# A change to a kernel

A Trainium2 kernel in Tile. Each change is traced through the code before it is run; then its result is given, and at the end why.

## The inputs

From the reference program:

~~~python
kernel_name = 'mk_flamingo_gated_d2_seqx_r4_4bfe82'
~~~

The reference program's inputs, by name, type and shape:

~~~text
x: float32 [4, 1024, 256]
ctx_1024: float32 [4, 77, 256]
mask_BxS2_bf0: bool [4, 77]
g_xattn: float32 [2]
g_ffn: float32 [2]
L0_xattn_Wq_c: float32 [256, 256]
L0_xattn_bq_c: float32 [256]
L0_xattn_Wk_s: float32 [256, 256]
L0_xattn_bk_s: float32 [256]
L0_xattn_Wv_s: float32 [256, 256]
L0_xattn_bv_s: float32 [256]
L0_xattn_Wq_s: float32 [256, 256]
L0_xattn_bq_s: float32 [256]
L0_xattn_Wk_c: float32 [256, 256]
L0_xattn_bk_c: float32 [256]
L0_xattn_Wv_c: float32 [256, 256]
L0_xattn_bv_c: float32 [256]
L0_xattn_Wg: float32 [256, 512]
L0_xattn_bg: float32 [256]
L0_ffn_Wr: float32 [256, 8]
L0_ffn_Wi: float32 [8, 256, 256]
L0_ffn_Wo: float32 [8, 256, 256]
L1_xattn_W: float32 [256, 256]
L1_xattn_b: float32 [256]
L1_ffn_w1_w: float32 [1024, 256]
L1_ffn_w1_s: float32 [1024]
L1_ffn_w2_w: float32 [1024, 256]
L1_ffn_w2_s: float32 [1024]
L1_ffn_h1_w: float32 [1024, 1024]
L1_ffn_h1_s: float32 [1024]
L1_ffn_h2_w: float32 [1024, 1024]
L1_ffn_h2_s: float32 [1024]
L1_ffn_w3_w: float32 [256, 1024]
L1_ffn_w3_s: float32 [256]
~~~

## The kernel

This version passes the check below. Lines that stand in the diff are not repeated here, as marked.

~~~python
from contextlib import ExitStack
import concourse.bass as bass
import concourse.tile as tile
from concourse import mybir
# ... lines 5 to 10 stand in the diff
AX = mybir.AxisListType
P = 128
NB, S, D = 4, 1024, 256
L = 77
NL = NB * L
E = 8
HID = 1024
DK = D // P
HK = HID // P
T4 = 4
TOK = T4 * P
NBLK = NB * S // TOK
PER_B = S // TOK
EPS = 1e-5
BIASES = ["L0_xattn_bk_s", "L0_xattn_bv_s", "L0_xattn_bq_s", "L0_xattn_bv_c", "L0_xattn_bq_c",
          "L0_xattn_bk_c", "L1_xattn_b"]
SCALES = ["L1_ffn_w1_s", "L1_ffn_w2_s", "L1_ffn_h1_s", "L1_ffn_h2_s"]
COL = {n: DK * i for i, n in enumerate(BIASES)}
COL |= {n: DK * len(BIASES) + HK * i for i, n in enumerate(SCALES)}
NCOL = DK * len(BIASES) + HK * len(SCALES)
@with_exitstack
# ... lines 32 to 54 stand in the diff
        return vecs[:, COL[name] + i : COL[name] + i + 1]
    x = [const.tile([P, T4, D], F32, tag=f"x{i}", name=f"x{i}") for i in range(NBLK)]
    def load_x(i):
# ... lines 58 to 128 stand in the diff
    load_x(1)
    wqT = square("Wq_sT")
# ... lines 131 to 156 stand in the diff
            pp = ps(f"p_{name}_{j}")[:, :NL]
            mm(pp, [(w[:, k, j * P : (j + 1) * P], src[:, k, :]) for k in range(DK)])
            if bias is None:
                nc.scalar.copy(o[:, j, :], pp)
            elif relu:
                nc.vector.tensor_scalar(o[:, j, :], pp, col(bias, j), 0.0, ALU.add, ALU.max)
# ... lines 163 to 295 stand in the diff
            m = new(f"{tag}m", 1)
            nc.vector.tensor_reduce(m, v, AX.X, ALU.max)
            eq = new(f"{tag}e")
            nc.vector.tensor_tensor(eq, v, wide(m), ALU.is_equal)
            nc.vector.tensor_tensor(
                eq, eq, rank.unsqueeze(1).to_broadcast([P, T4, E]), ALU.mult
            )
            nc.vector.tensor_reduce(m, eq, AX.X, ALU.max)
            nc.vector.tensor_tensor(eq, eq, wide(m), ALU.is_equal)
            return eq
        lg, mx = new("lg"), new("lm", 1)
        nc.vector.tensor_reduce(mx, pl, AX.X, ALU.max)
        nc.vector.tensor_tensor(lg, pl, wide(mx), ALU.subtract)
        one = first_of(lg, "f1")
        rest = new("rest")
        nc.vector.scalar_tensor_tensor(rest, one, -3.0e38, lg, ALU.mult, ALU.add)
        two = first_of(rest, "f2")
        w, sm, rc = new("w"), new("ws", 1), new("wr", 1)
        nc.scalar.activation(w, lg, AF.Exp)
        nc.vector.tensor_reduce(sm, w, AX.X, ALU.add)
        nc.vector.reciprocal(rc, sm)
        nc.vector.tensor_tensor(one, one, two, ALU.add)
        nc.vector.tensor_tensor(w, w, one, ALU.mult)
        nc.vector.tensor_tensor(w, w, wide(rc), ALU.mult)
        state["b", i] = xnT, w
    def b_back(i):
        xnT, w = state.pop(("b", i))
# ... lines 323 to 399 stand in the diff
            expert_weights(e)
        if b + 1 < NB:
            a_front(b + 1)
# ... lines 403 to 431 stand in the diff
    pos = (np.arange(S, dtype=f) + f(0.5)) * f(L / S) - f(0.5)
    pos = np.clip(pos, f(0.0), f(L - 1))
    lo = np.floor(pos).astype(np.int32)
    hi = np.minimum(lo + 1, L - 1)
    w = (pos - lo.astype(f)).astype(f)
    m = np.zeros((L, S), f)
    np.add.at(m, (lo, np.arange(S)), f(1.0) - w)
    np.add.at(m, (hi, np.arange(S)), w)
    return m
def kernel(**inputs):
    import numpy as np
    import concourse.bacc as bacc
    from concourse.bass_utils import run_bass_kernel_spmd
    v = {k: np.asarray(i) for k, i in inputs.items()}
    def columns(name):
        return v[name].reshape(-1, P).T
    arrays = {
        "x": v["x"].reshape(NB * S, D),
# ... lines 450 to 455 stand in the diff
        "interp": _interp_matrix(),
        "Wk_sT": v["L0_xattn_Wk_s"].T,
        "Wq_c": v["L0_xattn_Wq_c"],
        "Wq_sT": v["L0_xattn_Wq_s"].T,
        "Wk_c": v["L0_xattn_Wk_c"],
        "Wv_sT": v["L0_xattn_Wv_s"].T,
        "Wv_cT": v["L0_xattn_Wv_c"].T,
        "WgT": v["L0_xattn_Wg"].T,
        "L0_ffn_WiT": v["L0_ffn_Wi"].transpose(0, 2, 1),
        "L1_xattn_WT": v["L1_xattn_W"].T,
    }
    for n in ("L0_xattn_bv_s", "L0_xattn_bv_c", "L0_xattn_bg", "L0_ffn_Wr", "L0_ffn_Wo",
              "L1_ffn_w3_s"):
        arrays[n] = v[n]
    for n in ("w1_w", "w2_w", "h1_w", "h2_w", "w3_w"):
        arrays[f"L1_ffn_{n}T"] = v[f"L1_ffn_{n}"].T
    nc = bacc.Bacc("TRN2", target_bir_lowering=False, num_devices=1)
    fed, aps = {}, {}
    for name, arr in arrays.items():
        arr = np.ascontiguousarray(arr)
        fed[f"in_{name}"] = arr
        aps[name] = nc.dram_tensor(
            f"in_{name}", arr.shape, mybir.dt.from_np(arr.dtype), kind="ExternalInput"
        ).ap()
    o = nc.dram_tensor("out_x", (NB * S, D), F32, kind="ExternalOutput").ap()
    with tile.TileContext(nc) as tc:
        flamingo(tc, aps, o)
    r = run_bass_kernel_spmd(nc, [fed], core_ids=[0])
    return r.results[0]["out_x"].reshape(NB, S, D)
~~~

## The check

Each version is built for the chip and then run in the instruction-level simulator with its race detector on. The run must end, and the outputs must be finite and agree with the reference within bounds. A version can fail by a data race, a semaphore race, a deadlock, NaN or inf, wrong values, a read of memory that it has not written, or a refusal by the build. The simulator fills memory that was never written with NaN and refuses most reads of bytes that still belong to an earlier tile. Tile gives a tile its slot at its first write; tiles of one tag take their slots in the order in which the code first writes them, while other ready work may be reordered; a deadlock over slots is found when the kernel is built.

## Change 1, to the kernel above

~~~diff
--- before.py
+++ after.py
@@ -5,6 +5,8 @@
 from concourse._compat import with_exitstack
 from concourse.masks import make_identity
 F32 = mybir.dt.float32
+F32R = mybir.dt.float32r
+I32 = mybir.dt.int32
 U8 = mybir.dt.uint8
 AF = mybir.ActivationFunctionType
 ALU = mybir.AluOpType
@@ -32,23 +34,28 @@
 def flamingo(ctx: ExitStack, tc: tile.TileContext, a: dict, out: bass.AP):
     nc = tc.nc
     const = ctx.enter_context(tc.tile_pool(name="const", bufs=1))
-    ln = ctx.enter_context(tc.tile_pool(name="ln", bufs=4))
     small = ctx.enter_context(tc.tile_pool(name="small", bufs=4))
-    hp = ctx.enter_context(tc.tile_pool(name="hp", bufs=2))
     psum = ctx.enter_context(tc.tile_pool(name="psum", bufs=8, space=bass.MemoryType.PSUM))
     def ps(name):
         return psum.tile([P, 512], F32, tag="ps", name=name)
     def mm(o, pairs):
         for i, (lhsT, rhs) in enumerate(pairs):
             nc.tensor.matmul(o, lhsT=lhsT, rhs=rhs, start=i == 0, stop=i == len(pairs) - 1)
+    def mm3(o, pairs):
+        mm(o, [p for (lh, ll), (rh, rl) in pairs for p in ((lh, rh), (lh, rl), (ll, rh))])
+    def parts(pool, shape, tag, name, bufs=None):
+        kw = {} if bufs is None else {"bufs": bufs}
+        return tuple(
+            pool.tile(shape, F32R, tag=f"{tag}{s}", name=f"{name}{s}", **kw) for s in "hl"
+        )
+    def both(pair, f):
+        return tuple(f(t) for t in pair)
     def over_free(v, n):
         return v.rearrange("(o d) -> o d", o=1).broadcast_to([n, v.shape[0]])
     def rows(t):
         return t.rearrange("(k p) o -> p k o", p=P)
     ident = const.tile([P, P], F32, name="ident")
     make_identity(nc, ident)
-    eps = const.tile([P, 1], F32, name="eps")
-    nc.gpsimd.memset(eps, EPS)
     vecs = const.tile([P, NCOL], F32, name="vecs")
     nc.sync.dma_start(out=vecs, in_=a["vecs"])
     def col(name, i):
@@ -58,71 +65,99 @@
         nc.sync.dma_start(
             out=x[i], in_=a["x"][i * TOK : (i + 1) * TOK].rearrange("(t p) d -> p t d", p=P)
         )
-    def layernorm(i, what):
+    def layernorm(ln, i, what, whole=False, rows_of=None):
         name = f"{what}_{i}"
         st = small.tile([P, T4, 6], F32, tag="st", name=f"st_{name}")
         mv = small.tile([P, T4, 2], F32, tag="mv", name=f"mv_{name}")
         for t in range(T4):
             nc.vector.bn_stats(out=st[:, t, :], in_=x[i][:, t, :])
             nc.vector.bn_aggr(out=mv[:, t, :], in_=st[:, t, :])
-        sd = small.tile([P, T4], F32, tag="sd", name=f"sd_{name}")
-        nc.scalar.activation(sd, mv[:, :, 1], AF.Sqrt, bias=eps)
         rs = small.tile([P, T4], F32, tag="rs", name=f"rs_{name}")
-        nc.vector.reciprocal(rs, sd)
-        xn = ln.tile([P, T4, D], F32, tag="xn", name=f"xn_{name}")
+        nc.gpsimd.tensor_scalar(rs, mv[:, :, 1], EPS, -0.5, ALU.add, ALU.pow)
+        if rows_of:
+            xn = rows_of.tile([P, T4, D], F32, tag="xn", name=f"xn_{name}", bufs=4)
+            xn = [xn[:, t, :] for t in range(T4)]
+        else:
+            xn = [ln.tile([P, D], F32, tag="xn", name=f"xn_{name}_{t}", bufs=2) for t in range(T4)]
         for t in range(T4):
             nc.vector.tensor_scalar(
-                xn[:, t, :], x[i][:, t, :], mv[:, t, 0:1], rs[:, t : t + 1],
+                xn[t], x[i][:, t, :], mv[:, t, 0:1], rs[:, t : t + 1],
                 ALU.subtract, ALU.mult,
             )
-        xnT = ln.tile([P, DK, TOK], F32, tag="xnT", name=f"xnT_{name}", bufs=3)
+        if whole:
+            xnT = ln.tile([P, DK, TOK], F32, tag="xnTh", name=f"xnT_{name}")
+        else:
+            xnT = parts(ln, [P, DK, TOK], "xnT", f"xnT_{name}")
         for k in range(DK):
             pt = ps(f"pt_{name}_{k}")
             for t in range(T4):
                 nc.tensor.transpose(
-                    pt[:, t * P : (t + 1) * P], xn[:, t, k * P : (k + 1) * P], ident
+                    pt[:, t * P : (t + 1) * P], xn[t][:, k * P : (k + 1) * P], ident
                 )
-            nc.scalar.copy(xnT[:, k, :], pt)
+            if whole:
+                nc.scalar.copy(xnT[:, k, :], pt)
+            else:
+                hi, lo = xnT
+                nc.scalar.copy(hi[:, k, :], pt)
+                nc.vector.tensor_tensor(lo[:, k, :], pt, hi[:, k, :], ALU.subtract)
         return xn, xnT
-    def softmax(pool, scores, add, scale, name):
+    def softmax(pool, scores, scale, name):
         s = pool.tile([P, T4, L], F32, tag="sm", name=f"sm_{name}")
-        mx = small.tile([P, T4], F32, tag="mx", name=f"mx_{name}")
-        nc.vector.tensor_tensor(s, scores, add.unsqueeze(1).to_broadcast([P, T4, L]), ALU.add)
-        nc.vector.tensor_reduce(mx, s, AX.X, ALU.max)
+        mx = pool.tile([P, T4], F32, tag="mx", name=f"mx_{name}")
+        nc.vector.tensor_reduce(mx, scores, AX.X, ALU.max)
         nc.vector.tensor_tensor(
-            s, s, mx.unsqueeze(2).to_broadcast([P, T4, L]), ALU.subtract
+            s, scores, mx.unsqueeze(2).to_broadcast([P, T4, L]), ALU.subtract
         )
         nc.scalar.activation(s, s, AF.Exp, scale=scale)
-        sm = small.tile([P, T4], F32, tag="sum", name=f"sum_{name}")
+        sm = pool.tile([P, T4], F32, tag="sum", name=f"sum_{name}")
         nc.vector.tensor_reduce(sm, s, AX.X, ALU.add)
-        rc = small.tile([P, T4], F32, tag="rc", name=f"rc_{name}")
+        rc = pool.tile([P, T4], F32, tag="rc", name=f"rc_{name}")
         nc.vector.reciprocal(rc, sm)
         nc.vector.tensor_tensor(s, s, rc.unsqueeze(2).to_broadcast([P, T4, L]), ALU.mult)
         return s
-    def attention_scores(xT, kT, b, name):
+    def attention(pool, xT, kT, b, add, scale, name):
+        sp = ps(f"sp_{name}")
+        mm3(sp[:L, :], [
+            (both(kT, lambda t: t[:, k, b * L : (b + 1) * L]), both(xT, lambda t: t[:, k, :]))
+            for k in range(DK)
+        ])
+        sT = pool.tile([L, TOK], F32, tag="sT", name=f"sT_{name}")
+        nc.scalar.activation(sT, sp[:L, :], AF.Identity, bias=add)
         sc = ps(f"sc_{name}")[:, : T4 * L].rearrange("p (t l) -> p t l", l=L)
         for t in range(T4):
-            mm(sc[:, t, :], [
-                (xT[:, k, t * P : (t + 1) * P], kT[:, k, b * L : (b + 1) * L]) for k in range(DK)
-            ])
-        return sc
+            nc.tensor.transpose(sc[:, t, :], sT[:, t * P : (t + 1) * P], ident[:L, :L])
+        return softmax(pool, sc, scale, name)
     def transposed(pool, att, name):
         pt = ps(f"pat_{name}")
         for t in range(T4):
             nc.tensor.transpose(pt[:L, t * P : (t + 1) * P], att[:, t, :], ident)
-        aT = pool.tile([L, TOK], F32, tag="aT", name=f"aT_{name}")
-        nc.scalar.copy(aT, pt[:L, :])
+        aT = parts(pool, [L, TOK], "aT", f"aT_{name}")
+        nc.scalar.copy(aT[0], pt[:L, :])
+        nc.vector.tensor_tensor(aT[1], pt[:L, :], aT[0], ALU.subtract)
         return aT
-    pool_a = ExitStack()
-    ca = pool_a.enter_context(tc.tile_pool(name="ca", bufs=1))
-    wa = pool_a.enter_context(tc.tile_pool(name="wa", bufs=2))
-    def load(pool, name, shape, src, eng=None):
-        t = pool.tile(shape, F32, name=name)
+    def load(pool, name, shape, src, eng=None, dt=F32):
+        t = pool.tile(shape, dt, name=name)
         (eng or nc.sync).dma_start(out=t, in_=src)
         return t
-    def square(name):
-        return load(ca, f"w_{name}", [P, DK, D], rows(a[name]))
-    ctxT = load(ca, "ctxT", [P, DK, NL], rows(a["ctxT"]))
+    def split(pool, src, name):
+        pair = parts(pool, list(src.shape), name, name)
+        nc.scalar.copy(pair[0], src)
+        nc.vector.tensor_tensor(pair[1], src, pair[0], ALU.subtract)
+        return pair
+    def opened(stack, name, bufs, side="right"):
+        return stack.enter_context(
+            tc.tile_pool(name=name, bufs=bufs, side=side, reuse_waits="tile")
+        )
+    upto_c, upto_b, upto_a, setup = ExitStack(), ExitStack(), ExitStack(), ExitStack()
+    cm = opened(upto_c, "cm", 1)
+    ln = opened(upto_c, "ln", 2)
+    cb_ = opened(upto_b, "cb_", 1)
+    sb = opened(upto_b, "sb", 2)
+    ca = opened(upto_a, "ca", 1)
+    cs = opened(setup, "cs", 1)
+    def square(name, pool=None):
+        return load(pool or cs, f"w_{name}", [P, DK, D], rows(a[name]))
+    ctxT = load(cs, "ctxT", [P, DK, NL], rows(a["ctxT"]))
     wkT = square("Wk_sT")
     wq_c = square("Wq_c")
     load_x(0)
@@ -131,26 +166,29 @@
     wk_c = square("Wk_c")
     wvT = square("Wv_sT")
     wgT = load(ca, "wgT", [P, 2 * DK, D], rows(a["WgT"]))
-    wvcT = square("Wv_cT")
-    bvs_bc = load(ca, "bvs_bc", [L, D], over_free(a["L0_xattn_bv_s"], L))
+    wvcT = square("Wv_cT", ca)
+    bvs_bc = load(cs, "bvs_bc", [L, D], over_free(a["L0_xattn_bv_s"], L))
     bvc_bc = load(ca, "bvc_bc", [L, D], over_free(a["L0_xattn_bv_c"], L))
     bg_bc = load(ca, "bg_bc", [L, D], over_free(a["L0_xattn_bg"], L))
     gates = const.tile([P, 4], F32, name="gates")
     nc.sync.dma_start(out=gates[:, 0:2], in_=over_free(a["g_xattn"], P))
     nc.sync.dma_start(out=gates[:, 2:4], in_=over_free(a["g_ffn"], P))
-    interp = load(ca, "interp", [L, S], a["interp"])
+    interp = load(ca, "interp", [L, S], a["interp"], nc.gpsimd, F32R)
     for i in range(2, 4):
         load_x(i)
-    w1xT = load(const, "w1xT", [P, DK, D], rows(a["L1_xattn_WT"]))
-    wr = load(const, "wr", [P, DK, E], rows(a["L0_ffn_Wr"]))
-    mask = const.tile([P, NL], U8, name="mask")
+    w1x_raw = load(cs, "w1x_raw", [P, DK, D], rows(a["L1_xattn_WT"]))
+    wr_raw = load(cs, "wr_raw", [P, DK, E], rows(a["L0_ffn_Wr"]))
+    mask = cs.tile([P, NL], U8, name="mask")
     nc.sync.dma_start(out=mask, in_=over_free(a["mask"], P))
-    cv = load(const, "cv", [L, NB, D], a["ctx"].rearrange("b l d -> l b d"))
+    maskT = load(cs, "maskT", [L, NB], a["maskT"], dt=U8)
+    cv_raw = load(cs, "cv_raw", [L, NB, D], a["ctx"].rearrange("b l d -> l b d"))
     for i in range(4, NBLK):
         load_x(i)
     tg = const.tile([P, 4], F32, name="tg")
     nc.scalar.activation(tg, gates, AF.Tanh)
     GX0, GX1, GF0, GF1 = (tg[:, i : i + 1] for i in range(4))
+    gh = const.tile([P, 1], F32, name="gh")
+    nc.vector.tensor_scalar(gh, GX0, 0.5, None, ALU.mult)
     def context_proj(pool, w, src, name, bias=None, relu=False):
         o = pool.tile([P, DK, NL], F32, name=name)
         for j in range(DK):
@@ -163,133 +201,168 @@
             else:
                 nc.vector.tensor_scalar(o[:, j, :], pp, col(bias, j), None, ALU.add)
         return o
-    kT = context_proj(ca, wkT, ctxT, "kT", "L0_xattn_bk_s")
-    aT0 = context_proj(ca, wq_c, kT, "aT0")
-    qT = context_proj(ca, wqT, ctxT, "qT", "L0_xattn_bq_s")
-    bT0 = context_proj(ca, wk_c, qT, "bT0")
-    vT = context_proj(ca, wvT, ctxT, "vT", "L0_xattn_bv_s")
-    cb = ca.tile([P, NL], F32, name="cb")
-    pcb = ps("pcb")[:, :NL]
-    mm(pcb, [(col("L0_xattn_bq_c", k).to_broadcast([P, P]), kT[:, k, :]) for k in range(DK)])
-    nc.scalar.copy(cb, pcb)
-    dq = ca.tile([L, NB], F32, name="dq")
-    pdq = ps("pdq")
+    kT = context_proj(cs, wkT, ctxT, "kT", "L0_xattn_bk_s")
+    aT0 = split(ca, context_proj(cs, wq_c, kT, "aT0"), "aT0s")
+    qT = context_proj(cs, wqT, ctxT, "qT", "L0_xattn_bq_s")
+    bT0 = split(ca, context_proj(cs, wk_c, qT, "bT0"), "bT0s")
+    vT = context_proj(cs, wvT, ctxT, "vT", "L0_xattn_bv_s")
+    cb = ca.tile([L, 2 * NB], F32, name="cb")
+    pcb = ps("pcb")
     for b in range(NB):
-        mm(pdq[:L, b : b + 1],
-           [(qT[:, k, b * L : (b + 1) * L], col("L0_xattn_bk_c", k)) for k in range(DK)])
-    nc.scalar.copy(dq, pdq[:L, :NB])
-    vg = ca.tile([L, NB, 2 * D], F32, name="vg")
+        sl = slice(b * L, (b + 1) * L)
+        mm(pcb[:L, b : b + 1],
+           [(kT[:, k, sl], col("L0_xattn_bq_c", k)) for k in range(DK)])
+        mm(pcb[:L, NB + b : NB + b + 1],
+           [(qT[:, k, sl], col("L0_xattn_bk_c", k)) for k in range(DK)])
+    nc.scalar.copy(cb, pcb[:L, : 2 * NB])
+    vg = parts(ca, [L, NB, 2 * D], "vg", "vg")
     for b in range(NB):
         sl = slice(b * L, (b + 1) * L)
         pv = ps(f"pv_{b}")
         mm(pv[:L, :D], [(ctxT[:, k, sl], wvT[:, k, :]) for k in range(DK)])
-        tmp = wa.tile([L, D], F32, tag="tmp", name=f"v_{b}")
-        nc.vector.tensor_tensor(tmp, pv[:L, :D], bvs_bc, ALU.add)
-        nc.vector.tensor_scalar(vg[:, b, :D], tmp, GX0[:L], None, ALU.mult)
+        tmp = cs.tile([L, 2 * D], F32, tag="tmp", name=f"v_{b}")
+        nc.vector.tensor_tensor(tmp[:, :D], pv[:L, :D], bvs_bc, ALU.add)
+        nc.vector.tensor_scalar(tmp[:, :D], tmp[:, :D], gh[:L], None, ALU.mult)
         pg = ps(f"pg1_{b}")
         mm(pg[:L, :D], [(vT[:, k, sl], wgT[:, k, :]) for k in range(DK)])
-        nc.scalar.copy(vg[:, b, D:], pg[:L, :D])
+        nc.scalar.copy(tmp[:, D:], pg[:L, :D])
+        nc.scalar.copy(vg[0][:, b, :], tmp)
+        nc.vector.tensor_tensor(vg[1][:, b, :], tmp, vg[0][:, b, :], ALU.subtract)
+    w1x = split(cm, w1x_raw, "w1x")
+    ypT = split(cm, context_proj(cs, w1x_raw, ctxT, "ypT", "L1_xattn_b", relu=True), "ypTs")
+    mf = cs.tile([P, NL], F32, name="mf")
+    nc.vector.tensor_copy(mf, mask)
+    every = cs.tile([P, NB], F32, name="every")
+    nc.vector.tensor_reduce(every, mf.rearrange("p (b l) -> p b l", l=L), AX.X, ALU.min)
+    nc.vector.tensor_scalar(every, every, -3.0e38, -3.0e38, ALU.mult, ALU.add)
+    mb = cm.tile([L, NB], F32, name="mb")
+    nc.vector.tensor_copy(mb, maskT)
+    nc.vector.tensor_tensor(mb, mb, every[:L], ALU.mult)
+    nc.vector.tensor_scalar(cv_raw, cv_raw, GX1[:L], None, ALU.mult)
+    cv = split(cm, cv_raw, "cv")
+    rank = cb_.tile([P, E], F32, name="rank")
+    for e in range(E):
+        nc.gpsimd.memset(rank[:, e : e + 1], float(E - e))
+    wr = split(cb_, wr_raw, "wr")
+    we = parts(cb_, [P, DK, E, D], "we", "we")
+    setup.close()
+    wa = opened(upto_a, "wa", 2)
+    xa = opened(upto_a, "xa", 4)
     SC0 = 1.0 / 16.0
     state = {}
     def a_front(b):
-        xns, xnTs, atts = [], [], []
-        s2 = wa.tile([L, S], F32, tag="s2", name=f"s2_{b}")
+        xns, atts, p2s = [], [], []
+        m2 = wa.tile([L, PER_B], F32, tag="m2", name=f"m2_{b}")
         for j in range(PER_B):
-            xn, xnT = layernorm(b * PER_B + j, "a")
-            sc = attention_scores(xnT, aT0, b, f"a_{b}_{j}")
+            xn, xnT = layernorm(ln, b * PER_B + j, "a", rows_of=xa)
+            atts.append(attention(wa, xnT, aT0, b, cb[:, b : b + 1], SC0, f"a_{b}_{j}"))
             p2 = ps(f"p2_{b}_{j}")
-            mm(p2[:L, :], [(bT0[:, k, b * L : (b + 1) * L], xnT[:, k, :]) for k in range(DK)])
-            atts.append(softmax(wa_sm, sc, cb[:, b * L : (b + 1) * L], SC0, f"a_{b}_{j}"))
-            nc.vector.tensor_scalar(
-                s2[:, j * TOK : (j + 1) * TOK], p2[:L, :], dq[:, b : b + 1], None, ALU.add
+            mm3(p2[:L, :], [
+                (both(bT0, lambda t: t[:, k, b * L : (b + 1) * L]),
+                 both(xnT, lambda t: t[:, k, :])) for k in range(DK)
+            ])
+            nc.vector.tensor_reduce(m2[:, j : j + 1], p2[:L, :], AX.X, ALU.max)
+            p2s.append(p2)
+            xns.append(xn)
+        dq = cb[:, NB + b : NB + b + 1]
+        n2 = wa.tile([L, 1], F32, tag="n2", name=f"n2_{b}")
+        nc.vector.tensor_reduce(n2, m2, AX.X, ALU.max)
+        nc.vector.tensor_tensor(n2, n2, dq, ALU.add)
+        nc.vector.tensor_tensor(n2, dq, n2, ALU.subtract)
+        nc.vector.tensor_scalar(n2, n2, SC0, None, ALU.mult)
+        t2 = wa.tile([L, PER_B], F32, tag="t2", name=f"t2_{b}")
+        s2 = wa.tile([L, S], F32, tag="s2", name=f"s2_{b}", bufs=1)
+        for j in range(PER_B):
+            nc.scalar.activation(
+                s2[:, j * TOK : (j + 1) * TOK], p2s[j][:L, :], AF.Exp, bias=n2, scale=SC0,
+                accum_out=t2[:, j : j + 1],
             )
-            xns.append(xn)
-        m2 = small.tile([L, 1], F32, tag="m2", name=f"m2_{b}")
-        nc.vector.tensor_reduce(m2, s2, AX.X, ALU.max)
-        n2 = small.tile([L, 1], F32, tag="n2", name=f"n2_{b}")
-        nc.vector.tensor_scalar(n2, m2, -SC0, None, ALU.mult)
-        t2 = small.tile([L, 1], F32, tag="t2", name=f"t2_{b}")
-        nc.scalar.activation(s2, s2, AF.Exp, bias=n2, scale=SC0, accum_out=t2)
-        r2 = small.tile([L, 1], F32, tag="r2", name=f"r2_{b}")
-        nc.vector.reciprocal(r2, t2)
-        nc.vector.tensor_scalar(s2, s2, r2, None, ALU.mult)
-        state["a", b] = xns, atts, s2
+        r2 = wa.tile([L, 1], F32, tag="r2", name=f"r2_{b}")
+        nc.vector.tensor_reduce(r2, t2, AX.X, ALU.add)
+        nc.vector.reciprocal(r2, r2)
+        state["a", b] = xns, atts, s2, r2
     def a_back(b):
-        xns, atts, s2 = state.pop(("a", b))
+        xns, atts, s2, r2 = state.pop(("a", b))
         nt = PER_B * T4
-        s2T = wa.tile([P, nt, L], F32, tag="s2T", name=f"s2T_{b}")
+        s2T = wa.tile([P, nt, L], F32, tag="s2T", name=f"s2T_{b}", bufs=1)
         for j in range(PER_B):
             pt = ps(f"ps2T_{b}_{j}")[:, : T4 * L].rearrange("p (t l) -> p t l", l=L)
             for t in range(T4):
                 c = (j * T4 + t) * P
                 nc.tensor.transpose(pt[:, t, :], s2[:, c : c + P], ident[:L, :L])
             nc.scalar.copy(s2T[:, j * T4 : (j + 1) * T4, :], pt)
-        uT = wa.tile([P, DK, L], F32, tag="uT", name=f"uT_{b}")
+        def turned(src, name):
+            pt = ps(f"p_{name}")
+            for k in range(DK):
+                nc.tensor.transpose(
+                    pt[:, k * L : (k + 1) * L], src[:, k * P : (k + 1) * P], ident[:L, :L]
+                )
+            o = wa.tile([P, DK, L], F32, tag="turned", name=name)
+            nc.scalar.copy(o, pt[:, : DK * L].rearrange("p (k l) -> p k l", l=L))
+            return o
         pu = ps(f"pu_{b}")
-        for k in range(DK):
-            mm(pu[:, k * L : (k + 1) * L],
-               [(xns[t // T4][:, t % T4, k * P : (k + 1) * P], s2T[:, t, :]) for t in range(nt)])
-        nc.scalar.copy(uT, pu[:, : DK * L].rearrange("p (k l) -> p k l", l=L))
+        mm(pu[:L, :D], [(s2T[:, t, :], xns[t // T4][t % T4]) for t in range(nt)])
+        u = wa.tile([L, D], F32, tag="u", name=f"u_{b}", bufs=1)
+        nc.vector.tensor_scalar(u, pu[:L, :D], r2, None, ALU.mult)
+        uT = turned(u, f"uT_{b}")
         pr = ps(f"pr_{b}")
         mm(pr[:L, :D], [(uT[:, k, :], wvcT[:, k, :]) for k in range(DK)])
-        row = wa.tile([L, D], F32, tag="tmp", name=f"row_{b}")
+        row = wa.tile([L, D], F32, tag="row", name=f"row_{b}", bufs=1)
         nc.vector.tensor_tensor(row, pr[:L, :D], bvc_bc, ALU.add)
-        rg = wa.tile([L, D], F32, tag="rg", name=f"rg_{b}")
-        nc.vector.tensor_scalar(rg, row, GX0[:L], None, ALU.mult)
-        ng = wa.tile([L, 2 * D], F32, tag="ng", name=f"ng_{b}")
-        nc.vector.tensor_scalar(ng[:, :D], rg, -1.0, None, ALU.mult)
-        rT = wa.tile([P, DK, L], F32, tag="rT", name=f"rT_{b}")
-        pc = ps(f"pc_{b}")
-        for j in range(DK):
-            mm(pc[:, j * L : (j + 1) * L],
-               [(wvcT[:, k, j * P : (j + 1) * P], uT[:, k, :]) for k in range(DK)])
-            nc.vector.tensor_scalar(
-                rT[:, j, :], pc[:, j * L : (j + 1) * L], col("L0_xattn_bv_c", j), None, ALU.add
-            )
+        ng = wa.tile([L, 2 * D], F32, tag="tmp", name=f"ng_{b}")
+        nc.vector.tensor_scalar(ng[:, :D], row, gh[:L], -1.0, ALU.mult, ALU.mult)
+        rT = turned(row, f"rT_{b}")
         pg = ps(f"pg2_{b}")
         mm(pg[:L, :D], [(rT[:, k, :], wgT[:, DK + k, :]) for k in range(DK)])
         nc.vector.tensor_tensor(ng[:, D:], pg[:L, :D], bg_bc, ALU.add)
+        ngs = parts(wa, [L, 2 * D], "ng", f"ngs_{b}", bufs=1)
+        nc.scalar.copy(ngs[0], ng)
+        nc.vector.tensor_tensor(ngs[1], ng, ngs[0], ALU.subtract)
         for j in range(PER_B):
             i = b * PER_B + j
             aT = transposed(wa, atts[j], f"a_{i}")
-            gate = wa.tile([P, T4, D], F32, tag="gate", name=f"gate_{i}")
             for t in range(T4):
                 c = slice((j * T4 + t) * P, (j * T4 + t + 1) * P)
+                pa = ps(f"pa_{i}_{t}")
+                tc_ = slice(t * P, (t + 1) * P)
                 if t % 2 == 0:
                     pb = ps(f"pb_{i}_{t}")
                 sub = pb[:, (t % 2) * D : (t % 2 + 1) * D]
-                mm(sub, [(interp[:, c], rg)])
-                pa = ps(f"pa_{i}_{t}")
-                mm(pa, [(aT[:, t * P : (t + 1) * P], vg[:, b, :]), (interp[:, c], ng)])
-                g = gate[:, t, :]
-                nc.scalar.activation(g, pa[:, D:], AF.Sigmoid)
-                nc.vector.tensor_tensor(g, g, pa[:, :D], ALU.mult)
-                nc.vector.tensor_tensor(g, g, sub, ALU.add)
-            nc.gpsimd.tensor_tensor(x[i], x[i], gate, ALU.add)
-    we = hp.tile([P, DK, E, D], F32, tag="h", name="we")
+                mm(sub, [(interp[:, c], s[:, :D]) for s in ngs])
+                mm(pa, [(aT[0][:, tc_], vg[0][:, b, :]), (aT[0][:, tc_], vg[1][:, b, :]),
+                        (aT[1][:, tc_], vg[0][:, b, :])] + [(interp[:, c], s) for s in ngs])
+                g = wa.tile([P, D], F32, tag="gate", name=f"gate_{i}_{t}")
+                nc.scalar.activation(g, pa[:, D:], AF.Tanh, scale=0.5)
+                nc.vector.scalar_tensor_tensor(g, g, 1.0, pa[:, :D], ALU.add, ALU.mult)
+                nc.vector.scalar_tensor_tensor(g, sub, -2.0, g, ALU.mult, ALU.add)
+                nc.gpsimd.tensor_tensor(x[i][:, t, :], x[i][:, t, :], g, ALU.add)
     def expert_weights(e):
-        wiT = wa.tile([P, DK, D], F32, tag="wiT", name=f"wiT_{e}")
+        wiT = wa.tile([P, DK, D], F32, tag="wiT", name=f"wiT_{e}", bufs=1)
         nc.sync.dma_start(out=wiT, in_=rows(a["L0_ffn_WiT"][e]))
-        wo = wa.tile([P, DK, D], F32, tag="wo", name=f"wo_{e}")
+        wo = wa.tile([P, DK, D], F32, tag="wo", name=f"wo_{e}", bufs=1)
         nc.sync.dma_start(out=wo, in_=rows(a["L0_ffn_Wo"][e]))
         pw = ps(f"pw_{e}")
         for j in range(DK):
             mm(pw[:, j * D : (j + 1) * D],
                [(wiT[:, k, j * P : (j + 1) * P], wo[:, k, :]) for k in range(DK)])
-        for j in range(DK):
-            nc.vector.tensor_scalar(
-                we[:, j, e, :], pw[:, j * D : (j + 1) * D], GF0, None, ALU.mult
-            )
-    rank = const.tile([P, E], F32, name="rank")
-    for e in range(E):
-        nc.gpsimd.memset(rank[:, e : e + 1], float(E - e))
+        w = wa.tile([P, DK, D], F32, tag="wef", name=f"wef_{e}", bufs=1)
+        nc.vector.tensor_scalar(
+            w, pw.rearrange("p (j d) -> p j d", d=D), GF0, None, ALU.mult
+        )
+        nc.scalar.copy(we[0][:, :, e, :], w)
+        nc.vector.tensor_tensor(we[1][:, :, e, :], w, we[0][:, :, e, :], ALU.subtract)
     def b_front(i):
-        _, xnT = layernorm(i, "b")
+        _, xnT = layernorm(ln, i, "b")
+        pl8 = ps(f"pl8_{i}")
+        mm3(pl8[:E, :], [(both(wr, lambda t: t[:, k, :]), both(xnT, lambda t: t[:, k, :]))
+                         for k in range(DK)])
+        l8 = sb.tile([E, TOK], F32, tag="l8", name=f"l8_{i}", bufs=1)
+        nc.scalar.copy(l8, pl8[:E, :])
         pl = ps(f"pl_{i}")[:, : T4 * E].rearrange("p (t e) -> p t e", e=E)
         for t in range(T4):
-            mm(pl[:, t, :], [(xnT[:, k, t * P : (t + 1) * P], wr[:, k, :]) for k in range(DK)])
+            nc.tensor.transpose(pl[:, t, :], l8[:, t * P : (t + 1) * P], ident[:E, :E])
         def new(tag, n=E):
-            return small.tile([P, T4, n] if n > 1 else [P, T4], F32, tag=tag, name=f"{tag}_{i}")
+            return sb.tile([P, T4, n] if n > 1 else [P, T4], F32, tag=tag, name=f"{tag}_{i}")
         def wide(v):
             return v.unsqueeze(2).to_broadcast([P, T4, E])
         def first_of(v, tag):
@@ -323,77 +396,143 @@
         for t in range(T4):
             for e in range(0, E, 2):
                 pe = ps(f"pe_{i}_{t}_{e}")
-                mm(pe, [(xnT[:, k, t * P : (t + 1) * P],
-                         we[:, k, e : e + 2, :].rearrange("p e d -> p (e d)"))
-                        for k in range(DK)])
+                mm3(pe, [(both(xnT, lambda v: v[:, k, t * P : (t + 1) * P]),
+                          both(we, lambda v: v[:, k, e : e + 2, :].rearrange("p e d -> p (e d)")))
+                         for k in range(DK)])
                 for f in range(2):
                     nc.vector.scalar_tensor_tensor(
                         x[i][:, t, :], pe[:, f * D : (f + 1) * D],
                         w[:, t, e + f : e + f + 1], x[i][:, t, :], ALU.mult, ALU.add,
                     )
-    ypT = context_proj(const, w1xT, ctxT, "ypT", "L1_xattn_b", relu=True)
-    mb = const.tile([P, NL], F32, name="mb")
-    nc.vector.tensor_copy(mb, mask)
-    by_batch = mb.rearrange("p (b l) -> p b l", l=L)
-    every = const.tile([P, NB], F32, name="every")
-    nc.vector.tensor_reduce(every, by_batch, AX.X, ALU.min)
-    nc.vector.tensor_scalar(every, every, -3.0e38, -3.0e38, ALU.mult, ALU.add)
-    nc.vector.tensor_tensor(
-        by_batch, by_batch, every.unsqueeze(2).to_broadcast([P, NB, L]), ALU.mult
-    )
-    nc.vector.tensor_scalar(cv, cv, GX1[:L], None, ALU.mult)
     def c_front(i):
         b = i // PER_B
-        _, xnT = layernorm(i, "c")
-        xpT = wc.tile([P, DK, TOK], F32, tag="xpT", name=f"xpT_{i}")
+        _, xnT = layernorm(ln, i, "c")
+        xpT = parts(wc, [P, DK, TOK], "xpT", f"xpT_{i}", bufs=1)
         for j in range(DK):
             px = ps(f"px_{i}_{j}")
-            mm(px, [(w1xT[:, k, j * P : (j + 1) * P], xnT[:, k, :]) for k in range(DK)])
-            nc.scalar.activation(xpT[:, j, :], px, AF.Relu, bias=col("L1_xattn_b", j))
-        sc = attention_scores(xpT, ypT, b, f"c_{i}")
-        state["c", i] = softmax(wc, sc, mb[:, b * L : (b + 1) * L], 1.0, f"c_{i}")
+            mm3(px, [(both(w1x, lambda v: v[:, k, j * P : (j + 1) * P]),
+                      both(xnT, lambda v: v[:, k, :])) for k in range(DK)])
+            f = wc.tile([P, TOK], F32, tag="xpf", name=f"xpf_{i}_{j}")
+            nc.scalar.activation(f, px, AF.Relu, bias=col("L1_xattn_b", j))
+            nc.vector.tensor_copy(xpT[0][:, j, :], f)
+            nc.vector.tensor_tensor(xpT[1][:, j, :], f, xpT[0][:, j, :], ALU.subtract)
+        state["c", i] = attention(wc, xpT, ypT, b, mb[:, b : b + 1], 1.0, f"c_{i}")
     def c_back(i):
+        b = i // PER_B
         aT = transposed(wc, state.pop(("c", i)), f"c_{i}")
         for t in range(0, T4, 2):
             po = ps(f"pco_{i}_{t}").rearrange("p (t d) -> p t d", d=D)
             for f in range(2):
-                mm(po[:, f, :], [(aT[:, (t + f) * P : (t + f + 1) * P], cv[:, i // PER_B, :])])
+                c = slice((t + f) * P, (t + f + 1) * P)
+                mm3(po[:, f, :], [(both(aT, lambda v: v[:, c]), both(cv, lambda v: v[:, b, :]))])
             nc.vector.tensor_tensor(x[i][:, t : t + 2, :], x[i][:, t : t + 2, :], po, ALU.add)
-    def d_front(i):
-        state["d", i] = layernorm(i, "d")[1]
-    def d_back(i):
-        xnT = state.pop(("d", i))
-        h = hp.tile([P, HK, TOK], F32, tag="h", name=f"h0_{i}")
+    weights = {"w1": (DK, HID), "w2": (DK, HID), "h1": (HK, HID), "h2": (HK, HID), "w3": (HK, D)}
+    order = ("w1", "w2", "w3", "h1", "h2")
+    wsrc = {n: rows(a[f"L1_ffn_{n}_wT"]) for n in weights}
+    fw = {}
+    CH = 1024
+    def ffn_weight(n):
+        ks, o = weights[n]
+        fw[n] = wf.tile([P, ks, o], F32R, name=n)
+        nc.gpsimd.dma_start(out=fw[n], in_=wsrc[n])
+        step = CH // o
+        for k in range(0, ks, step):
+            raw = wraw.tile([P, step, o], F32, tag="raw", name=f"raw_{n}_{k}")
+            nc.sync.dma_start(out=raw, in_=wsrc[n][:, k : k + step, :])
+            nc.vector.tensor_tensor(
+                bits, bits, raw.rearrange("p k o -> p (k o)").bitcast(I32), ALU.bitwise_or
+            )
+    def low_bits():
+        w = CH
+        while w > 1:
+            w //= 2
+            nc.vector.tensor_tensor(
+                bits[:, :w], bits[:, :w], bits[:, w : 2 * w], ALU.bitwise_or
+            )
+        nc.vector.tensor_scalar(bits[:, 0:1], bits[:, 0:1], 0xFFF, None, ALU.bitwise_and)
+        f = const.tile([P, 2], F32, name="wider")
+        nc.vector.tensor_copy(f[:, 0:1], bits[:, 0:1])
+        nc.vector.tensor_scalar(f[:, 0:1], f[:, 0:1], 0.0, None, ALU.is_gt)
+        nc.gpsimd.memset(f[:, 1:2], 1.0)
+        pw = ps("pwider")
+        mm(pw[:1, :1], [(f[:, 0:1], f[:, 1:2])])
+        flag = const.tile([1, 1], I32, name="flag")
+        nc.vector.tensor_copy(flag, pw[:1, :1])
+        return nc.values_load(flag[:1, :1], min_val=0, max_val=P)
+    def finish(i, t, po, s3=None):
+        y = wd.tile([P, 2, D], F32, tag="y", name=f"y_{i}_{t}", bufs=2)
+        nc.vector.tensor_tensor(y, po, s3.unsqueeze(1).to_broadcast([P, 2, D]), ALU.mult)
+        nc.vector.tensor_tensor(y, y, x[i][:, t : t + 2, :], ALU.add)
+        r = i * TOK + t * P
+        nc.sync.dma_start(
+            out=out[r : r + 2 * P].rearrange("(t p) d -> p t d", p=P), in_=y
+        )
+    def d_two_passes(i, xnT):
+        def halves(f, o, name):
+            hi, lo = parts(hp, [P, TOK], "h", name)
+            nc.vector.tensor_copy(hi, f)
+            nc.vector.tensor_tensor(lo, f, hi, ALU.subtract)
+            return hi, lo
+        h = []
         for o in range(HK):
             osl = slice(o * P, (o + 1) * P)
-            p1 = ps(f"p1_{i}_{o}")
-            mm(p1, [(w1[:, k, osl], xnT[:, k, :]) for k in range(DK)])
-            p2 = ps(f"p2f_{i}_{o}")
-            mm(p2, [(w2[:, k, osl], xnT[:, k, :]) for k in range(DK)])
-            s = wd.tile([P, TOK], F32, tag="silu", name=f"silu_{i}_{o}")
+            p1, p2 = ps(f"p1_{i}_{o}"), ps(f"p2f_{i}_{o}")
+            for p, n in ((p1, "w1"), (p2, "w2")):
+                mm(p, [(fw[n][:, k, osl], v[:, k, :]) for k in range(DK) for v in xnT])
+            s = wd.tile([P, TOK], F32, tag="act", name=f"silu_{i}_{o}")
             nc.scalar.activation(s, p1, AF.Silu, scale=col("L1_ffn_w1_s", o))
             nc.vector.scalar_tensor_tensor(
-                h[:, o, :], p2, col("L1_ffn_w2_s", o), s, ALU.mult, ALU.mult
+                s, p2, col("L1_ffn_w2_s", o), s, ALU.mult, ALU.mult
             )
-        for n, (w, sc) in enumerate(((h1, "L1_ffn_h1_s"), (h2, "L1_ffn_h2_s"))):
-            g = hp.tile([P, HK, TOK], F32, tag="h", name=f"h{n + 1}_{i}")
+            h.append(halves(s, o, f"h0_{i}_{o}"))
+        for n in ("h1", "h2"):
+            g = []
             for o in range(HK):
-                ph = ps(f"ph_{i}_{n}_{o}")
-                mm(ph, [(w[:, k, o * P : (o + 1) * P], h[:, k, :]) for k in range(HK)])
-                nc.scalar.activation(g[:, o, :], ph, AF.Gelu, scale=col(sc, o))
+                ph = ps(f"p{n}_{i}_{o}")
+                mm(ph, [(fw[n][:, k, o * P : (o + 1) * P], v) for k in range(HK) for v in h[k]])
+                s = wd.tile([P, TOK], F32, tag="act", name=f"{n}_{i}_{o}")
+                nc.scalar.activation(s, ph, AF.Gelu, scale=col(f"L1_ffn_{n}_s", o))
+                g.append(halves(s, o, f"{n}s_{i}_{o}"))
             h = g
         for t in range(0, T4, 2):
             po = ps(f"pdo_{i}_{t}").rearrange("p (t d) -> p t d", d=D)
             for f in range(2):
                 c = slice((t + f) * P, (t + f + 1) * P)
-                mm(po[:, f, :], [(h[:, k, c], w3[:, k, :]) for k in range(HK)])
-            nc.vector.tensor_tensor(x[i][:, t : t + 2, :], x[i][:, t : t + 2, :], po, ALU.add)
-            r = i * TOK + t * P
-            nc.sync.dma_start(
-                out=out[r : r + 2 * P].rearrange("(t p) d -> p t d", p=P),
-                in_=x[i][:, t : t + 2, :],
+                mm(po[:, f, :], [(v[:, c], fw["w3"][:, k, :]) for k in range(HK) for v in h[k]])
+            finish(i, t, po, s3)
+    def d_whole(i, xnT):
+        def stream(n, o):
+            w = wd.tile([P, weights[n][0], P], F32, tag="stream", name=f"{n}w_{i}_{o}", bufs=4)
+            nc.sync.dma_start(out=w, in_=wsrc[n][:, :, o * P : (o + 1) * P])
+            return w
+        h = hp.tile([P, HK, TOK], F32, tag="h", name=f"h0_{i}")
+        for o in range(HK):
+            p1, p2 = ps(f"p1_{i}_{o}"), ps(f"p2f_{i}_{o}")
+            for p, n in ((p1, "w1"), (p2, "w2")):
+                w = stream(n, o)
+                mm(p, [(w[:, k, :], xnT[:, k, :]) for k in range(DK)])
+            s = wd.tile([P, TOK], F32, tag="act", name=f"silu_{i}_{o}")
+            nc.scalar.activation(s, p1, AF.Silu, scale=col("L1_ffn_w1_s", o))
+            nc.vector.scalar_tensor_tensor(
+                h[:, o, :], p2, col("L1_ffn_w2_s", o), s, ALU.mult, ALU.mult
             )
-    wa_sm = pool_a.enter_context(tc.tile_pool(name="wa_sm", bufs=4))
+        for n in ("h1", "h2"):
+            g = hp.tile([P, HK, TOK], F32, tag="h", name=f"{n}_{i}")
+            for o in range(HK):
+                w = stream(n, o)
+                ph = ps(f"p{n}_{i}_{o}")
+                mm(ph, [(w[:, k, :], h[:, k, :]) for k in range(HK)])
+                nc.scalar.activation(g[:, o, :], ph, AF.Gelu, scale=col(f"L1_ffn_{n}_s", o))
+            h = g
+        w3 = [stream("w3", o) for o in range(DK)]
+        for t in range(0, T4, 2):
+            po = ps(f"pdo_{i}_{t}").rearrange("p (t d) -> p t d", d=D)
+            for f in range(2):
+                c = slice((t + f) * P, (t + f + 1) * P)
+                for o in range(DK):
+                    mm(po[:, f, o * P : (o + 1) * P],
+                       [(h[:, k, c], w3[o][:, k, :]) for k in range(HK)])
+            finish(i, t, po, s3)
     a_front(0)
     for b in range(NB):
         for e in range(b * E // NB, (b + 1) * E // NB):
@@ -403,29 +542,42 @@
         else:
             b_front(0)
         a_back(b)
-    pool_a.close()
-    wf = ctx.enter_context(tc.tile_pool(name="wf", bufs=1))
-    w1 = load(wf, "w1", [P, DK, HID], rows(a["L1_ffn_w1_wT"]))
-    w2 = load(wf, "w2", [P, DK, HID], rows(a["L1_ffn_w2_wT"]))
-    w3 = load(wf, "w3", [P, HK, D], rows(a["L1_ffn_w3_wT"]))
-    h1 = load(wf, "h1", [P, HK, HID], rows(a["L1_ffn_h1_wT"]))
-    with tc.tile_pool(name="wc", bufs=2) as wc:
-        s3 = load(wc, "s3", [P, D], over_free(a["L1_ffn_w3_s"], P))
-        nc.vector.tensor_scalar(s3, s3, GF1, None, ALU.mult)
-        nc.gpsimd.tensor_tensor(w3, w3, s3.unsqueeze(1).to_broadcast([P, HK, D]), ALU.mult)
-        for i in range(NBLK):
-            b_front(i + 1) if i + 1 < NBLK else c_front(0)
-            b_back(i)
-        for i in range(NBLK):
-            c_front(i + 1) if i + 1 < NBLK else d_front(0)
-            c_back(i)
-    wh = ctx.enter_context(tc.tile_pool(name="wh", bufs=1))
-    wd = ctx.enter_context(tc.tile_pool(name="wd", bufs=2))
-    h2 = load(wh, "h2", [P, HK, HID], rows(a["L1_ffn_h2_wT"]))
+    upto_a.close()
+    wf = opened(ctx, "wf", 1, "left")
+    wraw = opened(upto_b, "wraw", 2)
+    bits = cm.tile([P, CH], I32, name="bits")
+    nc.gpsimd.memset(bits, 0)
+    s3 = load(const, "s3", [P, D], over_free(a["L1_ffn_w3_s"], P))
+    nc.vector.tensor_scalar(s3, s3, GF1, None, ALU.mult)
+    for n in ("w1", "w2", "w3", "h1"):
+        ffn_weight(n)
     for i in range(NBLK):
         if i + 1 < NBLK:
-            d_front(i + 1)
-        d_back(i)
+            b_front(i + 1)
+        b_back(i)
+    upto_b.close()
+    wf = opened(ctx, "wf2", 1, "left")
+    wc = wraw = opened(upto_c, "wc", 2)
+    ffn_weight("h2")
+    wider = low_bits()
+    c_front(0)
+    for i in range(NBLK):
+        if i + 1 < NBLK:
+            c_front(i + 1)
+        c_back(i)
+    upto_c.close()
+    with tc.If(wider == 0) as cmp:
+        with tc.tile_pool(name="hp", bufs=2 * HK) as hp, tc.tile_pool(name="wd", bufs=3) as wd, tc.tile_pool(name="ld", bufs=1) as ld:
+            nxt = layernorm(ld, 0, "d")[1]
+            for i in range(NBLK):
+                cur = nxt
+                d_two_passes(i, cur)
+                if i + 1 < NBLK:
+                    nxt = layernorm(ld, i + 1, "d")[1]
+    with cmp.Else():
+        with tc.tile_pool(name="hp", bufs=2) as hp, tc.tile_pool(name="wd", bufs=3) as wd, tc.tile_pool(name="le", bufs=2) as ld:
+            for i in range(NBLK):
+                d_whole(i, layernorm(ld, i, "e", whole=True)[1])
 def _interp_matrix():
     import numpy as np
     f = np.float32
@@ -450,6 +602,7 @@
         "ctx": v["ctx_1024"],
         "ctxT": v["ctx_1024"].reshape(NL, D).T,
         "mask": v["mask_BxS2_bf0"].reshape(NL),
+        "maskT": v["mask_BxS2_bf0"].T,
         "g_xattn": v["g_xattn"],
         "g_ffn": v["g_ffn"],
         "vecs": np.concatenate([columns(n) for n in BIASES + SCALES], axis=1),
~~~

### Trace

1. The diff, hunk by hunk.
 - Types: F32R and I32 are added.
 - Pools and helpers: the early `ln` and `hp` go. `mm3`, `parts` (hi/lo F32R pairs) and `both` come, and `eps` goes.
 - `layernorm`: `pow` on GpSimd, four [P, D] tiles of tag `xn` with bufs=2, or one whole tile from `xa`. xnT becomes a pair.
 - `softmax`, `attention`, `transposed`: scores are built [L, TOK], biased, then transposed back.
 - Right-side pools: cm, ln, cb_, sb, ca, cs.
 - Setup: aT0, bT0, vg, w1x, ypT, cv and wr are split. Masks `maskT` and `mb` are [L, NB].
 - `a_front`, `a_back`: `s2` and `s2T` bufs=1, `sm` in `wa` with bufs=2, tanh in place of sigmoid.
 - Experts: the result is split into `we`; b and c: three products. `b_front` transposes logits.
 - d: two branches behind `tc.If(wider == 0)`. Weight bits are ORed into `bits`.
 - Driver: pools opened and closed in a new order. `maskT` is fed.

2. `xn` with bufs=2 and four tiles. All four writes precede the transposes in code. Does xn[2] wait for ever? xn[0] is read by the transposes (k=0, t=0) and (k=1, t=0). These write pt_0 and pt_1, two different banks, and need only xn[0]. The first writes of pt_0 and pt_1 stay in code order. After (0,0), (0,1), (1,0), (1,1), both slots are free and xn[2], xn[3] follow. The two k groups interleave across banks, not in one, so no order inside a bank is broken. It needs two PSUM slots of eight.

3. `sm` was bufs=4 and is now 2 in `wa`. `a_front(0)` fills sm_a_0_0 and sm_a_0_1. `a_front(1)` comes before `a_back(0)`, whose `transposed` reads them. sm_a_1_0 waits on it, so which PSUM slots are held meanwhile? sc_a_1_0 and sc_a_1_1 wait for the subtract into `s`. p2_1_0 and p2_1_1 wait for s2_1, as `s2` has bufs=1 and s2_0 is still to be transposed. That is four of eight. The sp and pt tiles drain by themselves (sT has 2 slots, xnT has 2). `ps2T_0_0` gets a fifth slot, s2_0 is released after ps2T_0_1, and s2_1 is written. pu, uT, pr, rT, pg and ngs need nothing from batch 1. pat_a_0 then frees sm_a_0_0 and pat_a_1 frees sm_a_0_1. No cycle.

4. Middle trip b=1: `a_front(2)` needs `xa` slots of batch 0, released after pu_0. r2_2 takes r2_0's slot, read by then. ngs (bufs=1) of batch 1 waits for the last pa of batch 0. In the last trip `b_front(0)` replaces `a_front`, using ln and sb. Its x[0] was finished in `a_back(0)`.

5. PSUM groups. `pcb` takes eight groups of two matmuls, each with start, in one bank. A start clears bits, not data, over the bank in the 32-partition quadrants its output touches (the Trainium skill's PSUM page). Each group ends before the next starts, because same-bank TensorE work keeps queue order. `pb` halves, `po` halves and `pu[:L, :D]` follow the same form. `nc.scalar.copy(cb, pcb[:L, : 2 * NB])` reads only the eight written columns.

6. Gate algebra. ng[:, :D] = -row*g/2 and vg[:, :D] = v*g/2. pa[:, :D] = (att·v - row_i)*g/2. (1 + tanh(z/2)) = 2·sigmoid(z), so the product is sigmoid·g·(att·v - row_i). `sub * -2.0` adds g·row_i. This equals the former formula. `row` includes bvc_bc, and rT is its transpose, replacing the per-partition bias.

7. Second softmax. n2 = SC0·(dq - (m+dq)), that is -SC0·m. A constant per row of s2 cancels, so dropping dq from the exponent is sound. t2 gets one column per j, both written before the reduce. r2 is applied to `u`, rows L, before the transpose.

8. Mask. `mb = maskT * every[:L]`, [L, NB]. `every` is a min over all l of each batch, the same on every partition. Scores plus about -3e38 stay finite, are transposed against ident[:L, :L], and exponentiate to zero after the max subtraction. The all-masked case overflows in the same arithmetic as the old lines, so nothing new arises.

9. F32R legality. Casting DMAs (interp, fw) are issued from GpSimd, as the Trainium skill's DMA page demands. Pairs meet only pairs: interp with ngs, aT with vg and cv, xnT with w1x, wr, we and fw. In F32 stay s2T with xn, uT with wvcT and wiT with wo. GpSimd touches no PSUM: rs reads mv, and the x update reads g. VectorE instructions on PSUM have one PSUM input each: `(pt, hi)`, `(sub, g)`, `(g, pa)`.

10. Space, in bytes per partition, each tile rounded to 32.
 - const 34656 and small 640 give 35296.
 - cm 21344, ln 18432, cb_ 32928, sb 3648 and ca 38560 give 114912.
 - wa 41504 and xa 16384 bring phase a to 208096, under about 212,800.
 - Phase b: wf 57344 and wraw 8192, total 177184.
 - Phase c: wf2 32768 and wc 35456, total 200640.
 - Branch one: left 125408, hp 16·2·2048 = 65536, wd 6144 + 4096, ld 2048 + 8192, total 211424. Under about 212,800 by about 1,400.
 - Branch two: hp 32768, wd 26624 and le 10240, total 195040.
 It fits, though thinly in branch one.

11. Pool stack. On the right: cm, ln, cb_, sb, ca, cs. `setup.close()` pops cs, wa and xa go on top, `upto_a.close()` pops xa, wa, ca. wraw goes and leaves with upto_b. wc goes on ln and leaves with upto_c. Order is last in, first out. What `reuse_waits="tile"` does is not in the printed lines.

12. hp with 16 buffers per tag. h0 takes 8, h1 takes 8. h2's first tile needs h0_0 released, after all eight h1 groups read it. Those h1 tiles have slots. The next block's h0 takes h1's slots after h2. `act` (3) drains each o. xnT in `ld` is single, but block i+1's layernorm is coded after block i's w1/w2 matmuls.

13. `bits`. memset 0 comes first, then ORs over every chunk: w1, w2 k step 1, w3 step 4, h1 and h2 step 1, always 1024 columns. h2 comes before `low_bits()`. The fold reads disjoint halves. The mask 0xFFF marks weights that F32R would round. If any is found, `d_whole` uses F32 throughout, so both branches are accurate. `wider` has column 0 from bits and column 1 from memset, both written before the matmul. flag is written before `values_load`.

14. c and b order. State holds two `sm` tiles in wc (bufs=2) and two xnT pairs in ln (bufs=2) with two `w` tiles in sb. Each third write follows a release in the previous back part. The split leaves the expert choice nearly as exact as F32.

15. Weighing. No fault was followed to a failure. The riskiest new accesses are the `sm` and `s2` slots across `a_front(b+1)` and `a_back(b)`, closed by the `nc.tensor.transpose` reads in `a_back`, which need nothing of batch b+1. The margin of about 1,400 bytes in branch one and the unseen builder options remain as residual risk. The forecast is a pass.

Verdict before the run: it passes the check (chance of passing: 77 in 100).

### Result

The version was refused by the build.

~~~text
AssertionError: tensor_scalar on nc.gpsimd: op0=add and op1=pow must each be one of bypass, add, subtract, mult, max, min, is_equal, is_gt, is_ge, is_le, is_lt, the Pool engine's TENSOR_SCALAR op set (neuron-cc: NCC_IXCG966 "Instruction engine check failed (Pool)"; a bit-vector op pair is a Vector-engine-only form there, NCC_IBIR766). not_equal and the bit-vector ops run on nc.vector.tensor_scalar; divide, pow, mod and abs_max on neither engine's tensor_scalar
  line 635, in kernel: flamingo(tc, aps, o)
  line 536, in flamingo: a_front(0)
  line 257, in a_front: xn, xnT = layernorm(ln, b * PER_B + j, "a", rows_of=xa)
  line 76, in layernorm: nc.gpsimd.tensor_scalar(rs, mv[:, :, 1], EPS, -0.5, ALU.add, ALU.pow)
~~~

## Trying a fix

The message says that `tensor_scalar` on `nc.gpsimd` with op0=add and op1=pow is refused: pow is outside the Pool op set and is taken by neither engine's `tensor_scalar`. Line 76, in `layernorm`, is the change's `nc.gpsimd.tensor_scalar(rs, mv[:, :, 1], EPS, -0.5, ALU.add, ALU.pow)`, which replaced a Sqrt activation with bias `eps` and a reciprocal. It is reached at line 257 by the first call, `a_front(0)`. Moving the line to `nc.vector` would not help. The repair has to give (variance + EPS) to the power -0.5 from accepted ops: add EPS, Sqrt on ScalarE, reciprocal on VectorE, all in `rs`. Adding EPS first spares the removed `eps` tile, and working in `rs` spares the `sd` tile. No other printed `tensor_scalar` uses pow or divide, and no other one runs on `nc.gpsimd`.

~~~diff
--- before.py
+++ after.py
@@ -74,5 +74,7 @@
             nc.vector.bn_aggr(out=mv[:, t, :], in_=st[:, t, :])
         rs = small.tile([P, T4], F32, tag="rs", name=f"rs_{name}")
-        nc.gpsimd.tensor_scalar(rs, mv[:, :, 1], EPS, -0.5, ALU.add, ALU.pow)
+        nc.vector.tensor_scalar(rs, mv[:, :, 1], EPS, None, ALU.add)
+        nc.scalar.activation(rs, rs, AF.Sqrt)
+        nc.vector.reciprocal(rs, rs)
         if rows_of:
             xn = rows_of.tile([P, T4, D], F32, tag="xn", name=f"xn_{name}", bufs=4)
~~~

All three ops stand elsewhere in forms that the earlier version passed, and they give the same reciprocal root. They work in place in `rs`, so no tile, slot or byte is added and the margin of about 1,400 bytes of branch one stays. The refusal came in the first `layernorm`, so it may have hidden a later one: F32R operands, the right-side pools, slots of `xn` or `sm`, or the `tc.If` branches. That hidden part carries most of the risk. Chance of passing: 71 in 100.

The patched version passed the check.

The pass confirms that the `pow` line was the only fault this check meets, and that the feared slots and pools hold in it. Both `tc.If` branches were built, but a run executes only the one that `wider` selects, so the pass does not show the values of the other. The patched version was not run on a chip. The patch cures the fault. It gives up the change's removal of Sqrt from ScalarE in `layernorm`. One phrase of the forecast, "in forms that the earlier version passed", is too wide: the earlier Sqrt had `bias=eps` and wrote a separate `sd`.

## Why change 1 failed

The rule comes from the build message: each op of a `tensor_scalar` pair has to be in the op set of the engine that issues it, wherever the operands lie. The assertion fires while the kernel is traced, whatever the shapes, pools or slots. Before the change, the square root was an activation on ScalarE and the inverse a `reciprocal` on VectorE, so no `tensor_scalar` carried a power.

On a chip. The build refuses this version, so no program exists and nothing reaches a chip.

The trace in hindsight. Step 9 went wrong. It set out to check legality, but for GpSimd's compute instructions it tested only memory: "GpSimd touches no PSUM: rs reads mv". Step 1 had already listed "`pow` on GpSimd", and no later step asked whether that engine's `tensor_scalar` accepts the op. Step 9's "Pairs meet only pairs" is also false as worded: `interp` and each `fw` tile are single F32R tiles that meet pairs. The types still match, so this did not cause the refusal.

The line itself prints engine, instruction and both ops. The removed lines were a further sign, since engine and op pair were both new against the passing kernel. The exact set had to come from knowledge of the builder's checks.

Step 15 ranked the `sm` and `s2` slots as the riskiest access, although the build cannot get past the first `layernorm`. Steps 2 and 3, which found no cycle over the `xn` and `sm` slots, agree with the pass. The `small` total of 640 bytes in step 10 recounts correctly, and the patched version keeps it, as it works in place in `rs`.

To carry over. When a change moves arithmetic to `nc.gpsimd.tensor_scalar` or introduces a new ALU op there, check each op of the pair against that engine's op set, apart from the check of operand memory; `pow` is refused on both engines' `tensor_scalar`.
